# A change to a kernel

A Trainium2 kernel in raw Bass. Each change is traced through the code before it is run; then its result is given, and at the end why.

## The inputs

From the reference program:

~~~python
kernel_name = 'mk_adaln_ffn_d1_seqx_r4_f74301'
_drawn_inputs = setup_inputs
def setup_inputs(seed: int=0):
    np.random.seed(seed)
    _w = jnp.asarray
    def _rec_inputs():
        import jax
        import jax.numpy as jnp
        _rk = jax.random.key(seed)
        x = -1.394e-06 + 0.9999 * jax.random.normal(jax.random.fold_in(_rk, 1), (16, 256, 512), jnp.float32)
        _lenS = 256 - jax.random.randint(jax.random.fold_in(_rk, 7), (16,), 0, max(1, 256 // 4) + 1, jnp.int32)
        _lenS2 = 256 - jax.random.randint(jax.random.fold_in(_rk, 8), (16,), 0, max(1, 256 // 4) + 1, jnp.int32)
        cond_2048 = -0.00499425 + 1.0058 * jax.random.normal(jax.random.fold_in(_rk, 11), (16, 512), jnp.float32)
        return (x, cond_2048)
    x, cond_2048 = _rec_inputs()
    def _L0_cond_setup():
        import jax, jax.numpy as jnp
        import numpy as np
        B, T, D = (16, 128, 512)
        key = jax.random.key(seed)
        k0, k1, k2, k3 = jax.random.split(key, 4)
        scale = 1.0 / np.sqrt(D)
        return {'initial_state': jax.random.normal(k0, (B, D), jnp.float32), 'inputs': jax.random.normal(k1, (B, T, D), jnp.float32), 'W_ih': jax.random.normal(k2, (D, 3 * D), jnp.float32) * scale, 'W_hh': jax.random.normal(k3, (D, 3 * D), jnp.float32) * scale, 'b_ih': jnp.zeros((3 * D,), jnp.float32), 'b_hh': jnp.zeros((3 * D,), jnp.float32)}
    _L0_cond_all = _L0_cond_setup()
    _L0_cond_in = {k: v for k, v in _L0_cond_all.items() if k in ('W_ih', 'W_hh', 'b_ih', 'b_hh')}
    del _L0_cond_all
    def _L0_ffn_setup():
        import jax, jax.numpy as jnp
        import numpy as np
        IN_F, OUT_F = (512, 512)
        N_EXPERTS, RANK, TOP_K = (8, 128, 2)
        key = jax.random.key(seed)
        k_x, k_r, k_a, k_b = jax.random.split(key, 4)
        hidden_states = jax.random.normal(k_x, (4, 1024, IN_F), dtype=jnp.float32)
        router_w = jax.random.normal(k_r, (IN_F, N_EXPERTS), dtype=jnp.float32) * IN_F ** (-0.5)
        Wa = jax.random.normal(k_a, (N_EXPERTS, IN_F, RANK), dtype=jnp.float32) * IN_F ** (-0.5)
        Wb = jax.random.normal(k_b, (N_EXPERTS, RANK, OUT_F), dtype=jnp.float32) * RANK ** (-0.5)
        return {'hidden_states': hidden_states, 'router_w': router_w, 'Wa': Wa, 'Wb': Wb}
    _L0_ffn_all = _L0_ffn_setup()
    _L0_ffn_in = {k: v for k, v in _L0_ffn_all.items() if k in ('router_w', 'Wa', 'Wb')}
    del _L0_ffn_all
    return {'x': x, 'cond_2048': cond_2048, 'L0_cond_W_ih': _L0_cond_in['W_ih'], 'L0_cond_W_hh': _L0_cond_in['W_hh'], 'L0_cond_b_ih': _L0_cond_in['b_ih'], 'L0_cond_b_hh': _L0_cond_in['b_hh'], 'L0_ffn_router_w': _L0_ffn_in['router_w'], 'L0_ffn_Wa': _L0_ffn_in['Wa'], 'L0_ffn_Wb': _L0_ffn_in['Wb']}
def setup_inputs(seed=0):
    import zlib
    import numpy as np
    out = dict(_drawn_inputs(seed))
    spreads = {'L0_cond_b_ih': (0.0, 0.1), 'L0_cond_b_hh': (0.0, 0.1)}
    factors = {}
    for name, (base, spread) in spreads.items():
        noise = np.random.default_rng([zlib.crc32(name.encode()), seed]).standard_normal(out[name].shape)
        drawn = base * np.exp(spread * noise) if base else spread * noise
        out[name] = jnp.asarray(drawn.astype(out[name].dtype))
    for name, factor in factors.items():
        out[name] = (out[name] * factor).astype(out[name].dtype)
    return out
~~~

## The kernel

This version passes the check below. Parts that the changes do not touch are left out, as marked.

~~~python
from contextlib import ExitStack
import concourse.bass as bass
from concourse import mybir
F32 = mybir.dt.float32
F16 = mybir.dt.float16
BF16 = mybir.dt.bfloat16
U32 = mybir.dt.uint32
ALU = mybir.AluOpType
ACT = mybir.ActivationFunctionType
P = 128
PART_SCALE = 128.0
PROD_SCALE = PART_SCALE * PART_SCALE
TERMS = ((0, 0), (0, 1), (1, 0))
NORM_FLOOR = 1e-12
HN, RG, ZG = 0, 1, 2
def wait(eng, sem, value):
    if value > 0:
        eng.wait_ge(sem, value)
def gru_moe_kernel(nc, x, cond, W_ih, W_hh, b_ih, b_hh, router_w, Wa, Wb, out):
    B, T, D = x.shape
    NE, _, R = Wa.shape
# ... lines 22 to 28 stand in the diff
    assert B * 2 == 32 and R == P and D == K * P and K == 4 and NE == S == 8
    x_blocks = x.rearrange("b (n t) d -> n t b d", t=S)
    out_blocks = out.rearrange("b (n t) d -> n t b d", t=S)
    with ExitStack() as ctx:
        def sb(name, shape, dt=F32):
            return ctx.enter_context(nc.sbuf_tensor(name, shape, dt))
        def ps(name, shape):
            return ctx.enter_context(nc.psum_tensor(name, shape, F32))
        def sem(name):
            return ctx.enter_context(nc.semaphore(name))
        whh32 = sb("whh32", [P, K, 3, K, P])
        wih32 = sb("wih32", [P, K, 3, D])
        ih_place = wih32[:, :, :, :].rearrange("p k g n -> p (k g n)")
        hh_place = whh32[:, :, :, :, :].rearrange("p k g j c -> p (k g j c)")
        wb32 = ih_place[:, 0:NE * D].rearrange("p (e n) -> p e n", e=NE)
        wa32 = [place[:, n0:n0 + 2 * NE * R].rearrange("p (k e r) -> p k e r", k=2, e=NE)[:, k, :, :]
# ... lines 45 to 62 stand in the diff
        expert_no = sb("expert_no", [P, NE])
        col_less_row = sb("col_less_row", [P, P])
        ident = sb("ident", [P, P])
        XIN, XS = 5, 3
        cond_sb = sb("cond_sb", [P, P])
        cond_t = sb("cond_t", [P, K, 32])
        xin = sb("xin", [P, XIN, D])
# ... lines 70 to 76 stand in the diff
        hist = sb("hist", [P, HB, K, S, B])
        tr = sb("tr", [P, 3 * K, 32])
        pre = sb("pre", [P, 3, K, B])
        rr = sb("rr", [P, K * B])
        zz = sb("zz", [P, K, B])
        omz = sb("omz", [P, K * B])
        rhn = sb("rhn", [P, K, B])
        npre = sb("npre", [P, K, B])
# ... lines 85 to 87 left out
        hf = sb("hf", [P, 2, K, P], F16)
# ... lines 89 to 104 left out
        y = sb("y", [P, YB, 2, P], F16)
        acc = sb("acc", [P, D])
        outb = sb("outb", [P, D])
        gates = ps("gates", [P, 4 * P])
        zbank = ps("zbank", [P, 4 * P])
        pairs = [ps(f"pairs{i}", [P, 4 * P]) for i in range(2)]
# ... lines 111 to 122 stand in the diff
            return ybanks[m % 2]
        def o_at(m):
            return (nbank, obank)[m % 2] if m < LEFT else last_o[(m - LEFT) % len(last_o)]
# ... lines 126 to 133 stand in the diff
        whh_loaded = [sem(f"whh{k}_loaded") for k in range(K)]
        wih_loaded = [sem(f"wih{k}_loaded") for k in range(K)]
        wa_loaded = [[sem(f"wa{half}{k}_loaded") for k in range(K)] for half in range(2)]
        wb_loaded = [sem(f"wb{e}_loaded") for e in range(NE)]
# ... lines 138 to 141 left out
        first_loaded = [sem(f"first{b}_loaded") for b in range(FIRST)]
# ... lines 143 to 148 left out
        xlo_ready = sem("xlo_ready")
        x_turned = [sem(f"x{i}_turned") for i in range(2)]
# ... lines 151 to 158 stand in the diff
        rh_turned = sem("rh_turned")
        r_summed = sem("r_summed")
        hn_summed = sem("hn_summed")
        z_turned = sem("z_turned")
# ... lines 163 to 171 left out
        both_parts_ready = sem("both_parts_ready")
        hf_ready = sem("hf_ready")
        sq_ready = sem("sq_ready")
        sq_step = sem("sq_step")
        logits_done = sem("logits_done")
# ... lines 177 to 184 left out
        y_done = sem("y_done")
        yhi_ready = sem("yhi_ready")
        y32_ready = sem("y32_ready")
        ylo_ready = sem("ylo_ready")
        o_done = sem("o_done")
        acc_done = sem("acc_done")
# ... lines 191 to 194 left out
        def upper_half(part):
            return sqs[:, part, :].bitcast(BF16).rearrange("p (c h) -> p c h", h=2)[:, :, 1]
# ... lines 197 to 210 stand in the diff
                parts = [whh[:, p, k, :, col * P:(col + 1) * P] for p in range(2)]
                SPLITS.append((whh_loaded[k], 16, src, parts[0], [(src, parts[0], parts[1])]))
        for k in range(K):
            split_ih(k)
        N_IH_SPLITS = len(SPLITS)
# ... lines 216 to 220 left out
        def split_wa(half):
            for k in range(K):
                src = wa32[k][:, half_of(half), :]
                parts = [wa[:, p, k, half_of(half), :] for p in range(2)]
                SPLITS.append((wa_loaded[half][k], 16, src, parts[0], [(src, parts[0], parts[1])]))
        def split_wb(e):
            src = wb32[:, e, :]
# ... lines 228 to 246 left out
        def _(sp):
# ... lines 248 to 253 left out
            def turn_x(b, part, half):
                ks = slice(half * K // 2, (half + 1) * K // 2)
# ... lines 256 to 264 left out
            def load_late(i):
                if i < 2 * K:
                    half, k = i // K, i % K
                    if i == K // 2:
                        sp.wait_ge(weights_split, splits_before(N_GRU_SPLITS))
                    sp.dma_start(wa32[k][:, half_of(half), :], Wa[half_of(half)].rearrange("e (p k) r -> k p e r", k=K)[k]
                                 ).then_inc(wa_loaded[half][k], 16)
                else:
                    e = i - 2 * K
                    sp.dma_start(wb32[:, e, :], Wb[e]).then_inc(wb_loaded[e], 16)
            def beside(n):
                i, s = n // S, n % S
                sp.wait_ge(h_ready, n + 1)
                if LEAD + n < 2 * K + NE:
# ... lines 279 to 281 left out
                if 1 <= i and i + 2 < NB:
                    b = i + 2
# ... lines 284 to 290 stand in the diff
                    if s == 4:
                        sp.wait_ge(xlo_begun, b + 1 - FIRST)
                        turn_x(b, 1, 0)
                    if s == 7:
                        sp.wait_ge(xlo_ready, b + 1)
                        turn_x(b, 1, 1)
                if 1 <= i and i + 3 < NB and s in (2, 3):
                    load_x(i + 3, s - 2)
                if 2 <= i and s in (5, 6):
                    store(i - 2, s - 5)
            sp.wait_ge(consts_ready, 2)
# ... lines 302 to 311 stand in the diff
            for b in (1, 2):
                sp.wait_ge(whh_loaded[b], 16)
                load_first(b)
            sp.wait_ge(weights_split, splits_before(N_IH_SPLITS))
# ... lines 316 to 321 left out
            sp.wait_ge(acc_done, T)
            sp.dma_start(out_blocks[NB - 1, :, :, 0:D // 2], outb[:, 0:D // 2]).then_inc(out_sent, 16)
            sp.wait_ge(out_sent, 32 * (NB - 1) + 16)
            sp.wait_ge(last_half_sent, 16)
        @block.gpsimd
        def _(pool):
            nc.gpsimd.memset(cond_sb[:, :], 0.0).then_inc(consts_ready, 1)
            nc.gpsimd.memset(bias_h[:, :, :], 0.0)
            nc.gpsimd.memset(bias_i[:, :, :], 0.0).then_inc(consts_ready, 1)
# ... lines 331 to 350 left out
            def split_x(b, half, n):
                of = slice(half * D // 2, (half + 1) * D // 2)
                pool.wait_ge(xhi_ready, b + 1)
                pool.wait_ge(x_scaled, b - 2)
# ... lines 355 to 368 stand in the diff
                wait(pool, logits_done, f)
# ... lines 370 to 375 stand in the diff
                pool.wait_ge(yhi_ready, m + 1)
                pool.wait_ge(y32_ready, m + 1)
                wait(pool, o_done, m - YB + 1)
                nc.gpsimd.tensor_tensor(y[:, m % YB, 1, :], y32[:, m % 2, :], y[:, m % YB, 0, :], ALU.subtract
                                        ).then_inc(ylo_ready, 1)
            def invert_norm(f):
# ... lines 382 to 386 left out
                wait(pool, wt_ready, f)
                nc.gpsimd.tensor_tensor(rnorm[:, :], normf[:, :], root_pow[:, :], ALU.pow).then_inc(rnorm_step, 1)
            def gaps(f):
                pool.wait_ge(top_step, f * TOP_STEPS + 1)
                wait(pool, wt_ready, f)
# ... lines 392 to 396 left out
                wait(pool, comb_ready, f)
                for t in range(2):
                    nc.gpsimd.tensor_scalar(pick[:, t, :], expert_no[:, :], top_no[:, t:t + 1], 1 / PROD_SCALE,
                                            ALU.is_equal, ALU.mult).then_inc(pick_ready, 1)
            def combine(f):
                pool.wait_ge(pick_ready, 2 * (f + 1))
                pool.wait_ge(wt_ready, f + 1)
                wait(pool, comb_ready, f)
                nc.gpsimd.tensor_scalar(second[:, :], pick[:, 1, :], wt[:, 1:2], None, ALU.mult
                                        ).then_inc(second_ready, 1)
            def prepare_state():
                pool.wait_ge(cond_turned, 1)
                nc.gpsimd.tensor_scalar(hist[:, past(-1), :, S - 1, :], cond_t[:, :, 0:B], PART_SCALE, None, ALU.mult
                                        ).then_inc(h_ready, 1)
# ... lines 411 to 440 stand in the diff
                for part in range(2):
                    less_upper_half(NB - 1, part)
                for m in range(LAST, T):
                    low_y(m)
                    if m == LAST + 1:
                        invert_norm(NB - 1)
# ... lines 447 to 453 left out
        def _(act):
            for k in range(K):
                if k == 2:
                    act.dma_start(xin[:, 0, :], x_blocks[0]).then_inc(first_loaded[0], 16)
                act.dma_start(wih32[:, k, :, :].rearrange("p g n -> p (g n)"), W_ih[k * P:(k + 1) * P, :]
                              ).then_inc(wih_loaded[k], 16)
            def split_weights(n):
                loaded, count, src, hi, _ = SPLITS[n]
# ... lines 462 to 467 left out
            def split_x(b):
                act.wait_ge(xin_loaded[b % 2], 32 * ((b - FIRST) // 2 + 1))
                wait(act, x_turned[b % 2], 64 * ((b - FIRST) // 2))
                nc.scalar.activation(xh[:, b % 2, 0, :], xin[:, b % XIN, :], ACT.Copy, scale=PART_SCALE
                                     ).then_inc(xhi_ready, 1)
            def scale_x(b):
                wait(act, xlo_ready, b)
                nc.scalar.activation(x128[:, :], xin[:, b % XIN, :], ACT.Copy, scale=PART_SCALE).then_inc(x_scaled, 1)
            def seed(n):
                q = n % 2
                act.wait_ge(pair_done, n // 2 + 1)
                wait(act, rh_turned, n)
                nc.scalar.activation(gates[:, 0:2 * P], pairs[n // 2 % 2][:, 0:2 * P], ACT.Copy,
                                     scale=step_rows[:, q:q + 1]).then_inc(seeded, 1)
            def seed_z(n):
# ... lines 483 to 502 stand in the diff
                                     ).then_inc(both_parts_ready, 1)
            def gru_step(n):
                act.wait_ge(r_summed, n + 1)
                nc.scalar.activation(rr[:, :], pre[:, RG, :, :].rearrange("p k b -> p (k b)"), ACT.Sigmoid,
                                     scale=1 / PROD_SCALE).then_inc(r_ready, 1)
# ... lines 508 to 511 left out
                nc.scalar.activation(zz[:, :, :].rearrange("p k b -> p (k b)"), zpre, ACT.Sigmoid,
                                     scale=1 / PROD_SCALE).then_inc(z_ready, 1)
                nc.scalar.activation(omz[:, :], zpre, ACT.Sigmoid, scale=-1 / PROD_SCALE)
                act.wait_ge(npre_ready, n + 1)
                nc.scalar.activation(nn[:, :], npre[:, :, :].rearrange("p k b -> p (k b)"), ACT.Tanh,
                                     scale=1 / PROD_SCALE).then_inc(n_ready, 1)
# ... lines 518 to 520 left out
            def square(f):
                wait(act, sq_step, (f - 1) * SQ_STEPS + 1)
                act.wait_ge(h_ready, (f + 1) * S + 1)
                nc.scalar.activation(sq[:, :], hist[:, f % HB, :, :, :].rearrange("p k s b -> p (k s b)"), ACT.Square
                                     ).then_inc(sq_ready, 1)
            def gather_states(f, part):
                act.wait_ge(both_parts_ready, 2 * ((f + 1) * S + 1))
                wait(act, logits_done, f)
                nc.scalar.activation(hf[:, part, :, :].rearrange("p k (s b) -> p (k s) b", b=B),
                                     hparts[:, f % HB, :, :, part * B:(part + 1) * B].rearrange(
                                         "p k s b -> p (k s) b"), ACT.Copy).then_inc(hf_ready, 1)
            def read_router(f):
                act.wait_ge(logits_done, f + 1)
                wait(act, top_step, f * TOP_STEPS)
                wait(act, rnorm_step, f * RN_STEPS)
                nc.scalar.activation(router[:, :], router_bank(f)[:, P:P + NE + 1], ACT.Copy).then_inc(router_read, 1)
            def weigh(f):
                act.wait_ge(rnorm_step, (f + 1) * RN_STEPS)
                act.wait_ge(gap_ready, 3 * f + 2)
                wait(act, comb_ready, f)
                nc.scalar.activation(wt[:, :], gap[:, :], ACT.Sigmoid, scale=rnorm[:, :]).then_inc(wt_ready, 1)
            def split_y(m):
                act.wait_ge(y_done, m + 1)
                wait(act, o_done, m - YB + 1)
                nc.scalar.activation(y[:, m % YB, 0, :], y_at(m)[:, 0:P], ACT.Copy, scale=1 / PART_SCALE
                                     ).then_inc(yhi_ready, 1)
                wait(act, ylo_ready, m - 1)
# ... lines 548 to 564 stand in the diff
                    scale_x(i + 2)
                if n == 0:
                    split_first(2)
# ... lines 568 to 574 stand in the diff
                    split_y(m)
                    if m == LAST + 1:
                        read_router(NB - 1)
                    if m == LAST + 2:
                        weigh(NB - 1)
                act.wait_ge(last_half_done, 1)
                act.dma_start(out_blocks[NB - 1, :, :, D // 2:D], outb[:, D // 2:D]).then_inc(last_half_sent, 16)
            act.wait_ge(consts_ready, 4)
            nc.scalar.activation(table_use[:, :], ones[:, :], ACT.Sigmoid)
            for n in range(N_GRU_SPLITS):
# ... lines 585 to 587 left out
                if n == N_IH_SPLITS:
                    keep_biases()
# ... lines 590 to 602 stand in the diff
                copy_high(n)
                beside(n)
            last_experts()
        @block.vector
        def _(dve):
            def split_first(b):
                hi, lo = [xs[:, b, part, :, :].rearrange("p k t -> p (k t)") for part in range(2)]
                dve.wait_ge(xhi_ready, b + 1)
                nc.vector.scalar_tensor_tensor(out=lo, in0=first_banks[b][:, :], scalar=PART_SCALE, in1=hi,
                                               op0=ALU.mult, op1=ALU.subtract).then_inc(xlo_ready, 1)
# ... lines 613 to 628 left out
            def gru_step(n):
# ... lines 630 to 633 left out
                nc.vector.tensor_tensor(pre[:, RG, :, :], tr[:, RG * K:(RG + 1) * K, 0:B],
                                        tr[:, RG * K:(RG + 1) * K, B:2 * B], ALU.add).then_inc(r_summed, 1)
# ... lines 636 to 638 left out
                nc.vector.tensor_tensor(pre[:, HN, :, :], tr[:, HN * K:(HN + 1) * K, 0:B],
                                        tr[:, HN * K:(HN + 1) * K, B:2 * B], ALU.add).then_inc(hn_summed, 1)
                dve.wait_ge(z_turned, n + 1)
                nc.vector.tensor_tensor(pre[:, ZG, :, :], tr[:, 2 * K:3 * K, 0:B], tr[:, 2 * K:3 * K, B:2 * B],
                                        ALU.add).then_inc(z_summed, 1)
                dve.wait_ge(hn_summed, n + 1)
# ... lines 645 to 654 stand in the diff
                dve.wait_ge(n_ready, n + 1)
                nc.vector.scalar_tensor_tensor(out=u[:, :], in0=nn[:, :], scalar=PART_SCALE, in1=omz[:, :],
                                               op0=ALU.mult, op1=ALU.mult).then_inc(u_ready, 1)
                dve.wait_ge(u_ready, n + 1)
                uu = u[:, :].rearrange("p (k b) -> p k b", b=B)
# ... lines 660 to 665 stand in the diff
                nc.vector.max(top[:, :], router[:, 0:NE]).then_inc(top_step, 1)
                dve.wait_ge(top_step, f * TOP_STEPS + 1)
                nc.vector.max_index(top_at[:, :], top[:, :], router[:, 0:NE]).then_inc(top_step, 1)
            def add_expert(m):
                f, e = m // NE, m % NE
                dve.wait_ge(o_done, m + 1)
                if e == NE - 1:
                    wait(dve, out_sent, 32 * f)
                wait(dve, acc_done, m)
                if e == 0:
                    dve.wait_ge(second_ready, f + 1)
                    nc.vector.scalar_tensor_tensor(out=comb[:, :], in0=pick[:, 0, :], scalar=wt[:, 0:1],
                                                   in1=second[:, :], op0=ALU.mult, op1=ALU.add).then_inc(comb_ready, 1)
                    dve.wait_ge(comb_ready, f + 1)
                if m == T - 1:
                    for n0 in (0, D // 2):
                        of = slice(n0, n0 + D // 2)
                        nc.vector.scalar_tensor_tensor(out=outb[:, of], in0=o_at(m)[:, of], scalar=comb[:, e:e + 1],
                                                       in1=acc[:, of], op0=ALU.mult, op1=ALU.add
                                                       ).then_inc(last_half_done if n0 else acc_done, 1)
                    return
                nc.vector.scalar_tensor_tensor(out=(outb if e == NE - 1 else acc)[:, :], in0=o_at(m)[:, :],
                                               scalar=comb[:, e:e + 1],
                                               in1=(xin[:, f % XIN, :] if e == 0 else acc[:, :]),
# ... lines 690 to 695 stand in the diff
                    rank_experts(i - 1)
                if n < FIRST - 1:
                    split_first(n + 1)
                if 0 <= n - 1 < len(SPLITS) - N_GRU_SPLITS:
# ... lines 700 to 705 left out
            for n in range(N_GRU_SPLITS):
                split_weights(n)
                if n == 8:
                    split_first(0)
                if n == 8:
# ... lines 711 to 716 stand in the diff
            last_experts()
        @block.tensor
        def _(pe):
# ... lines 720 to 725 left out
            def product(held, out, lhsT, rhs, start, stop, cols=P, col0=0):
                if held:
                    return matmul_held(out, lhsT, rhs, cols, col0, start, stop)
                return nc.tensor.matmul(out, lhsT, rhs, start=start, stop=stop, skip_group_check=True)
            def turned(b, k, part):
# ... lines 731 to 738 stand in the diff
                mm.then_inc(first_turned, 1)
            def wait_turned(b):
                if b < FIRST:
# ... lines 742 to 792 stand in the diff
                pe.wait_ge(z_seeded, 1)
                pe.wait_ge(both_parts_ready, 2)
                sides = ((gates, slice(0, 2 * P), rh_done), (zbank, slice(2 * P, 3 * P), z_done))
                for pw in range(2):
                    for k in range(K):
# ... lines 798 to 801 left out
                        for bank, cols, done in sides:
                            for j in range(K):
                                mm = nc.tensor.matmul(bank[32 * j:32 * j + 32, 0:cols.stop - cols.start],
                                                      (st if pw else prior)[:, k, :], whh[:, pw, k, j, cols],
                                                      start=False, stop=(pw == 1 and k == K - 1), skip_group_check=True)
                            if pw == 1 and k == K - 1:
                                mm.then_inc(done, 1)
            def state_part(n):
# ... lines 810 to 816 left out
                pe.wait_ge(both_parts_ready, 2 * (n + 1))
                for k in range(K):
                    for j in range(K):
                        mm = nc.tensor.matmul(gates[32 * j:32 * j + 32, 0:2 * P], prior[:, k, :],
                                              whh[:, 0, k, j, 0:2 * P], start=False, stop=(k == K - 1),
                                              skip_group_check=True)
                mm.then_inc(rh_done, 1)
                pe.wait_ge(z_seeded, n + 1)
                for k in range(K):
                    for pw in range(2):
                        for j in range(K):
                            mm = product(pw == 1, zbank[32 * j:32 * j + 32, 0:P], prior[:, k, :],
                                         whh[:, pw, k, j, 2 * P:3 * P], False, pw == 1 and k == K - 1, 2 * B, 32 * j)
                mm.then_inc(z_done, 1)
            def route(f):
                bank = router_bank(f)
                if f == 0:
                    pe.wait_ge(weights_split, splits_before(N_RW_SPLITS))
# ... lines 835 to 842 stand in the diff
                    nc.tensor.matmul(bank[:, P + NE:P + NE + 1], upper_half(part), ones_bf[:, :],
                                     start=(part == 0), stop=(part == 2), skip_group_check=True)
                pe.wait_ge(hf_ready, 2 * (f + 1))
                n = 0
                for k in range(K):
                    for ph, pw in TERMS:
                        mm = product((ph, pw) == (0, 1), bank[:, P:P + NE], hf[:, ph, k, :], rw[:, pw, k, :], n == 0,
# ... lines 850 to 870 stand in the diff
                if m - LEFT in FROM_PAIRS:
                    pe.wait_ge(seeded, T)
                    pe.wait_ge(z_seeded, T)
                elif m - LEFT == FROM_OBANK:
                    pe.wait_ge(acc_done, LEFT)
                elif m - LEFT == FROM_GATES:
                    pe.wait_ge(rh_turned, T)
                elif m - LEFT == FROM_ZBANK:
                    pe.wait_ge(z_turned, T)
                elif m > LEFT:
                    pe.wait_ge(acc_done, m - len(last_o) + 1)
                else:
                    wait(pe, acc_done, m - 1)
            def expert_up(m):
                pe.wait_ge(ylo_ready, m + 1)
                wait_sum_bank(m)
                for n, (ph, pw) in enumerate(TERMS):
# ... lines 888 to 899 stand in the diff
                    for g in range(4):
                        rows = slice(32 * g, 32 * g + 32)
# ... lines 902 to 926 stand in the diff
                expert_up(LEFT)
                expert_up(LEFT + 1)
                for m in range(LAST, T):
                    expert_down(m)
# ... lines 931 to 937 left out
            for g, n_cols in ((gates, 2), (zbank, 1)):
                for c in range(n_cols):
                    mm = nc.tensor.matmul(g[:, c * P:(c + 1) * P], zeros, zeros, start=(c == 0), stop=(c == n_cols - 1),
                                          skip_group_check=True)
                mm.then_inc(primed, 1)
            pe.wait_ge(ident_step, 2)
            turn_first(0)
            put_first_biases()
# ... lines 946 to 958 stand in the diff
            last_experts()
_INS = ['x', 'cond_2048', 'L0_cond_W_ih', 'L0_cond_W_hh', 'L0_cond_b_ih', 'L0_cond_b_hh', 'L0_ffn_router_w',
        'L0_ffn_Wa', 'L0_ffn_Wb']
def kernel(**inputs):
# ... lines 963 to 967 left out
    for name in _INS:
        a = np.ascontiguousarray(inputs[name])
        arrays[f"in_{name}"] = a
        args.append(nc.dram_tensor(f"in_{name}", a.shape, mybir.dt.from_np(a.dtype), kind="ExternalInput").ap())
    shape = inputs['x'].shape
    args.append(nc.dram_tensor("out_0", shape, F32, kind="ExternalOutput").ap())
    gru_moe_kernel(nc, *args)
    return run_bass_kernel_spmd(nc, [arrays], core_ids=[0]).results[0]["out_0"]
~~~

## The check

Each version is built for the chip and then run in the instruction-level simulator with its race detector on. The run must end, and the outputs must be finite and agree with the reference within bounds. A version can fail by a data race, a semaphore race, a deadlock, NaN or inf, wrong values, a read of memory that it has not written, or a refusal by the build. The simulator fills memory that was never written with NaN and refuses most reads of bytes that still belong to an earlier tile.

## Change 1, to the kernel above

~~~diff
--- before.py
+++ after.py
@@ -22,7 +22,10 @@
     K = D // P
     S = P // B
     NB = T // S
-    DOWN, UP, ADD = S + 1, S + 4, S + 4
+    DOWN = (11, 11, 12, 13, 15, 15, 16, 17)
+    UP = (12, 13, 14, 14, 16, 17, 18, 18)
+    FIRST_UNITS = (3, 6, 5)
+    ADD = S + 4
     YB = 6
     AHEAD = 3
     FIRST = 3
@@ -45,18 +48,15 @@
                 for place, n0 in ((ih_place, NE * D), (hh_place, 0)) for k in range(2)]
         rw32 = sb("rw32", [P, K, NE])
         whh = sb("whh", [P, 2, K, K, 3 * P], F16)
-        wx = sb("wx", [P, 2, K, K, 2 * P], F16)
-        win = sb("win", [P, 2, K, K, P], F16)
+        wx = sb("wx", [P, 2, K, K, 3 * P], F16)
         wa = sb("wa", [P, 2, K, NE, R], F16)
         wb = sb("wb", [P, 2, NE, D], F16)
         rw = sb("rw", [P, 2, K, NE], F16)
-        bias_h = sb("bias_h", [P, 3, P])
-        bias_i = sb("bias_i", [P, 2, P])
-        bias_sums = sb("bias_sums", [P, 2 * P])
+        bias_h = sb("bias_h", [P, 4, P])
+        bias_i = sb("bias_i", [P, 3, P])
+        bias_sums = sb("bias_sums", [P, 3 * P])
         spread_rows = sb("spread_rows", [P, P])
         step_rows = sb("step_rows", [P, 2])
-        bias_n = sb("bias_n", [P, K])
-        bias_n_scaled = sb("bias_n_scaled", [P, K])
         ones = sb("ones", [P, 1])
         root_pow = sb("root_pow", [P, 1])
         table_use = sb("table_use", [P, 1])
@@ -70,7 +70,7 @@
         x128 = sb("x128", [P, D])
         xh = sb("xh", [P, 2, 2, D], F16)
         xs = sb("xs", [P, XS, 2, K, P], F16)
-        gi_n = sb("gi_n", [P, 2, K, P])
+        gi_n = sb("gi_n", [P, 2, K, 32])
         HB = 3
         st = sb("st", [P, K, 32], F16)
         hparts = sb("hparts", [P, HB, K, S, 32], F16)
@@ -111,12 +111,16 @@
         nbank = ps("nbank", [P, 4 * P])
         ybanks = [ps(f"ybank{i}", [P, 4 * P]) for i in range(2)]
         obank = ps("obank", [P, 4 * P])
-        LAST, LEFT = T - S, T - UP
+        LAST, LEFT = T - S, T - ADD
         last_o = pairs + [obank, gates, zbank]
         FROM_PAIRS, FROM_OBANK, FROM_GATES, FROM_ZBANK = (0, 1), 2, 3, 4
         first_banks = [obank, ybanks[0], obank]
-        def n_at(b, m):
-            return (ybanks[1], zbank, nbank, obank)[m] if b == 0 else nbank
+        def downs_at(n):
+            if n >= T - 3:
+                return ((LEFT - 1, LEFT), (LEFT + 1,), (LEFT + 2, LEFT + 3))[n - T + 3]
+            return [n - DOWN[e] + e for e in range(NE) if DOWN[e] % S == n % S and n >= DOWN[e]]
+        def ups_at(n):
+            return [n - UP[e] + e for e in range(NE) if UP[e] % S == n % S and n >= UP[e]]
         def router_bank(f):
             return ybanks[1] if f < NB - 1 else nbank
         def y_at(m):
@@ -126,8 +130,6 @@
         consts_ready = sem("consts_ready")
         cond_loaded = sem("cond_loaded")
         bias_loaded = sem("bias_loaded")
-        bias_n_loaded = sem("bias_n_loaded")
-        bias_n_ready = sem("bias_n_ready")
         bias_done = sem("bias_done")
         bias_kept = sem("bias_kept")
         bias_put = sem("bias_put")
@@ -151,8 +153,7 @@
         pair_done = sem("pair_done")
         primed = sem("primed")
         seeded = sem("seeded")
-        gi_done = sem("gi_done")
-        gi_ready = sem("gi_ready")
+        n_turned = sem("n_turned")
         z_seeded = sem("z_seeded")
         rh_done = sem("rh_done")
         z_done = sem("z_done")
@@ -197,14 +198,10 @@
         SQ_STEPS, TOP_STEPS, RN_STEPS = 4, 2, 2
         SPLITS = []
         def split_ih(k):
-            for g in range(2):
+            for g in range(3):
                 src = wih32[:, k, g, :].rearrange("p (j c) -> p j c", j=K)
                 parts = [wx[:, p, k, :, g * P:(g + 1) * P] for p in range(2)]
                 SPLITS.append((wih_loaded[k], 16, src, parts[0], [(src, parts[0], parts[1])]))
-            src = wih32[:, k, 2, :]
-            parts = [win[:, p, k, :, :] for p in range(2)]
-            src = src.rearrange("p (q m) -> p m q", m=K)
-            SPLITS.append((wih_loaded[k], 16, src, parts[0], [(src, parts[0], parts[1])]))
         def split_hh(k):
             for g, col in ((0, RG), (1, ZG), (2, HN)):
                 src = whh32[:, k, g, :, :]
@@ -284,7 +281,6 @@
                     if s == 0:
                         sp.wait_ge(xhi_ready, b + 1)
                         wait(sp, pair_done, S // 2 * (b - XS + 1))
-                        wait(sp, gi_done, K * (b - XS + 1))
                         turn_x(b, 0, 0)
                     if s == 1:
                         turn_x(b, 0, 1)
@@ -302,10 +298,9 @@
             groups = "(g j c) -> j g c"
             sp.dma_start(bias_h[0:P:32, HN, :], b_hh[2 * D:3 * D].rearrange("(j c) -> j c", j=K)).then_inc(bias_loaded, 16)
             sp.dma_start(bias_h[0:P:32, RG:ZG + 1, :], b_hh[0:2 * D].rearrange(groups, g=2, j=K)).then_inc(bias_loaded, 16)
-            sp.dma_start(bias_i[0:P:32, :, :], b_ih[0:2 * D].rearrange(groups, g=2, j=K)).then_inc(bias_loaded, 16)
+            sp.dma_start(bias_i[0:P:32, :, :], b_ih.rearrange(groups, g=3, j=K)).then_inc(bias_loaded, 16)
             for j in range(K):
                 sp.dma_start(cond_sb[32 * j:32 * j + B, :], cond[:, j * P:(j + 1) * P]).then_inc(cond_loaded, 16)
-            sp.dma_start(bias_n[:, :], b_ih[2 * D:3 * D].rearrange("(p k) -> p k", k=K)).then_inc(bias_n_loaded, 16)
             for k in range(K):
                 load_hh(k)
             sp.dma_start(rw32[:, :, :], router_w.rearrange("(p k) e -> p k e", k=K)).then_inc(rw_loaded, 16)
@@ -355,14 +350,10 @@
                 pool.wait_ge(both_parts_ready, 2 * (n + 2))
                 low = nc.gpsimd.tensor_tensor(xh[:, b % 2, 1, of], x128[:, of], xh[:, b % 2, 0, of], ALU.subtract)
                 low.then_inc(xlo_ready if half else xlo_begun, 1)
-            def gather_states(f, part):
-                pool.wait_ge(both_parts_ready, 2 * ((f + 1) * S + 2))
-                wait(pool, logits_done, f)
-                nc.gpsimd.tensor_copy(hf[:, part, :, :].rearrange("p k (s b) -> p (k s) b", b=B),
-                                      hparts[:, f % HB, :, :, part * B:(part + 1) * B].rearrange(
-                                          "p k s b -> p (k s) b")).then_inc(hf_ready, 1)
             def fold_squares(f):
                 pool.wait_ge(sq_ready, f + 1)
+                if f < NB - 1:
+                    pool.wait_ge(both_parts_ready, 2 * ((f + 1) * S + 2))
                 nc.gpsimd.tensor_tensor(sq2[:, :], sq[:, 0:2 * P], sq[:, 2 * P:4 * P], ALU.add).then_inc(sq_step, 1)
             def add_squares(f):
                 pool.wait_ge(sq_step, f * SQ_STEPS + 1)
@@ -370,6 +361,8 @@
                 nc.gpsimd.tensor_tensor(sqs[:, 0, :], sq2[:, 0:P], sq2[:, P:2 * P], ALU.add).then_inc(sq_step, 1)
             def less_upper_half(f, part):
                 pool.wait_ge(sq_step, f * SQ_STEPS + 2 + part)
+                if f < NB - 1:
+                    pool.wait_ge(both_parts_ready, 2 * ((f + 1) * S + 3 + part))
                 nc.gpsimd.tensor_tensor(sqs[:, part + 1, :], sqs[:, part, :], upper_half(part), ALU.subtract
                                         ).then_inc(sq_step, 1)
             def low_y(m):
@@ -411,30 +404,24 @@
                 pool.wait_ge(h_ready, 1)
                 pool.wait_ge(primed, 2)
                 nc.gpsimd.tensor_copy(st[:, :, 0:B], hist[:, past(-1), :, S - 1, :]).then_inc(hhi_ready, 1)
-                pool.wait_ge(bias_n_loaded, 16)
-                nc.gpsimd.tensor_scalar(bias_n_scaled[:, :], bias_n[:, :], PROD_SCALE, None, ALU.mult
-                                        ).then_inc(bias_n_ready, 1)
             prepare_state()
             def beside(n):
                 i, s = n // S, n % S
                 if s == 0 and 1 <= i:
-                    for part in range(2):
-                        gather_states(i - 1, part)
                     fold_squares(i - 1)
                     add_squares(i - 1)
-                    for part in range(2):
-                        less_upper_half(i - 1, part)
-                if s in (2, 5) and 1 <= i and i + 2 < NB:
-                    split_x(i + 2, s // 3, n)
+                if s in (1, 2) and 1 <= i:
+                    less_upper_half(i - 1, s - 1)
                 if s == 3 and 1 <= i:
                     invert_norm(i - 1)
-                if s % 2 and 0 <= n - DOWN:
-                    low_y(n - DOWN)
-                    low_y(n - DOWN + 1)
+                if s == 4 and 1 <= i:
+                    combine(i - 1)
+                if s in (4, 6) and 1 <= i and i + 2 < NB:
+                    split_x(i + 2, s // 6, n)
+                for m in (downs_at(n - 1) + downs_at(n) if s == 1 else [] if s == 0 else downs_at(n)):
+                    low_y(m)
                 if s == 3 and 1 <= i:
                     gaps(i - 1)
-                if s == 4 and 1 <= i:
-                    combine(i - 1)
             def last_experts():
                 fold_squares(NB - 1)
                 add_squares(NB - 1)
@@ -483,20 +470,15 @@
                 q = n % 2
                 act.wait_ge(pair_done, n // 2 + 1)
                 wait(act, z_turned, n)
-                if n == 0:
-                    act.wait_ge(gi_ready, 2)
                 nc.scalar.activation(zbank[:, 0:P], pairs[n // 2 % 2][:, 2 * P:3 * P], ACT.Copy,
                                      scale=step_rows[:, q:q + 1]).then_inc(z_seeded, 1)
             def keep_biases():
                 act.wait_ge(bias_done, 1)
-                nc.scalar.activation(bias_sums[:, :], pairs[1][:, P:3 * P], ACT.Copy).then_inc(bias_kept, 1)
+                nc.scalar.activation(bias_sums[:, :], pairs[1][:, P:4 * P], ACT.Copy).then_inc(bias_kept, 1)
             def put_biases(p):
                 act.wait_ge(z_seeded, 2 * (p - 1))
-                nc.scalar.activation(pairs[p % 2][:, P:3 * P], bias_sums[:, :], ACT.Copy).then_inc(bias_put, 1)
-            def add_gi_bias(b, m):
-                act.wait_ge(gi_done, K * b + m + 1)
-                nc.scalar.activation(gi_n[:, b % 2, m, :], n_at(b, m)[:, 0:P], ACT.Identity,
-                                     bias=bias_n_scaled[:, m:m + 1]).then_inc(gi_ready, 1)
+                act.wait_ge(n_turned, p - 1)
+                nc.scalar.activation(pairs[p % 2][:, P:4 * P], bias_sums[:, :], ACT.Copy).then_inc(bias_put, 1)
             def copy_high(n):
                 act.wait_ge(hhi_ready, n + 2)
                 nc.scalar.activation(hparts[:, past(n), :, n % S, 0:B], st[:, :, 0:B], ACT.Copy
@@ -548,17 +530,16 @@
                 nc.scalar.activation(y32[:, m % 2, :], y_at(m)[:, 0:P], ACT.Copy, scale=1 / PART_SCALE).then_inc(y32_ready, 1)
             def beside(n):
                 i, s = n // S, n % S
-                if s % 2 and 0 <= n - DOWN:
-                    split_y(n - DOWN)
-                    split_y(n - DOWN + 1)
                 if s % 2 == 0 and n + 4 < T:
                     put_biases(n // 2 + 2)
-                if s % 2 and i + 1 < NB:
-                    add_gi_bias(i + 1, s // 2)
+                if s == 7:
+                    square(i)
+                for m in downs_at(n):
+                    split_y(m)
+                if s in (0, 1) and 1 <= i:
+                    gather_states(i - 1, s)
                 if s == 3 and 1 <= i:
                     weigh(i - 1)
-                if s == 0 and 1 <= i:
-                    square(i - 1)
                 if s == SPLIT_AT and i + 3 < NB:
                     split_x(i + 3)
                 if s == SCALE_AT and 1 <= i and i + 2 < NB:
@@ -568,7 +549,6 @@
                 if 0 <= n < len(SPLITS) - N_GRU_SPLITS:
                     split_weights(N_GRU_SPLITS + n)
             def last_experts():
-                square(NB - 1)
                 for part in range(2):
                     gather_states(NB - 1, part)
                 for m in range(LAST, T):
@@ -590,13 +570,8 @@
                     copy_high(-1)
                     act.wait_ge(consts_ready, N_CONST)
                 if n == N_IH_SPLITS + 3:
-                    act.wait_ge(bias_n_ready, 1)
-                    add_gi_bias(0, 0)
-                    add_gi_bias(0, 1)
                     seed(0)
                     seed_z(0)
-            add_gi_bias(0, 2)
-            add_gi_bias(0, 3)
             split_first(1)
             for n in range(T):
                 gru_step(n)
@@ -645,10 +620,9 @@
                 dve.wait_ge(r_ready, n + 1)
                 nc.vector.tensor_tensor(rhn[:, :, :].rearrange("p k b -> p (k b)"), rr[:, :],
                                         pre[:, HN, :, :].rearrange("p k b -> p (k b)"), ALU.mult).then_inc(rhn_ready, 1)
-                if n % S == 0:
-                    dve.wait_ge(gi_ready, K * (n // S + 1))
+                dve.wait_ge(n_turned, n // 2 + 1)
                 dve.wait_ge(rhn_ready, n + 1)
-                nc.vector.tensor_tensor(npre[:, :, :], rhn[:, :, :], gi_n[:, n // S % 2, :, n % S * B:(n % S + 1) * B],
+                nc.vector.tensor_tensor(npre[:, :, :], rhn[:, :, :], gi_n[:, n // 2 % 2, :, n % 2 * B:(n % 2 + 1) * B],
                                         ALU.add).then_inc(npre_ready, 1)
                 dve.wait_ge(z_ready, n + 1)
                 nc.vector.tensor_tensor(v[:, :, :], zz[:, :, :], hist[:, past(n - 1), :, (n - 1) % S, :], ALU.mult)
@@ -660,6 +634,11 @@
                 nc.vector.tensor_tensor(st[:, :, 0:B], uu, v[:, :, :], ALU.add).then_inc(hhi_ready, 1)
                 nc.vector.tensor_tensor(hist[:, past(n), :, n % S, :], uu, v[:, :, :], ALU.add).then_inc(h_ready, 1)
                 high_low(n)
+            def turn_n(p, seeds):
+                dve.wait_ge(pair_done, p + 1)
+                wait(dve, z_seeded, seeds)
+                nc.vector.transpose(gi_n[:, p % 2, :, :], pairs[p % 2][:, 3 * P:4 * P].rearrange("p (c k) -> p k c", k=K)
+                                    ).then_inc(n_turned, 1)
             def rank_experts(f):
                 dve.wait_ge(router_read, f + 1)
                 wait(dve, gap_ready, 3 * f)
@@ -690,6 +669,8 @@
                                                op0=ALU.mult, op1=ALU.add).then_inc(acc_done, 1)
             def beside(n):
                 i, s = n // S, n % S
+                if s in (0, 2, 5, 6) and n // 2 + 1 < T // 2:
+                    turn_n(n // 2 + 1, n + 2 if s == 5 else 0)
                 if 0 <= n - ADD < T:
                     add_expert(n - ADD)
                 if s == 3 and 1 <= i <= NB:
@@ -711,6 +692,7 @@
                     turn_state()
                 if n == N_IH_SPLITS:
                     low_state()
+            turn_n(0, 0)
             for n in range(T):
                 gru_step(n)
                 beside(n)
@@ -731,8 +713,6 @@
                 return xs[:, b % XS, part, k, :]
             def turn_first(b):
                 pe.wait_ge(first_loaded[b], 16)
-                if b == 2:
-                    pe.wait_ge(gi_ready, K)
                 for k in range(K):
                     mm = nc.tensor.transpose(first_banks[b][:, k * P:(k + 1) * P], xin[:, b, k * P:(k + 1) * P],
                                              ident[:, :])
@@ -742,51 +722,34 @@
                     pe.wait_ge(xlo_ready, b + 1)
                 else:
                     pe.wait_ge(x_turned[b % 2], 64 * ((b - FIRST) // 2 + 1))
-            def pair_part(p, ks):
+            def pair_part(p, units):
                 bank, b, t0 = pairs[p % 2], 2 * p // S, 2 * p % S * B
-                if 0 in ks:
+                if 0 in units:
                     if p == 1:
                         pe.wait_ge(bias_kept, 1)
                     wait(pe, bias_put, p - 1)
                     wait_turned(b)
-                for k in ks:
-                    for ph, pw in TERMS:
-                        for j in range(K):
-                            mm = product((ph, pw) == (0, 1), bank[32 * j:32 * j + 32, P:3 * P],
-                                         turned(b, k, ph)[:, t0:t0 + 2 * B], wx[:, pw, k, j, :], False, k == K - 1,
-                                         2 * B, 32 * j)
-                if K - 1 in ks:
+                for unit in units:
+                    k, (ph, pw) = unit // len(TERMS), TERMS[unit % len(TERMS)]
+                    for j in range(K):
+                        mm = product((ph, pw) == (0, 1) and unit > units[0], bank[32 * j:32 * j + 32, P:4 * P],
+                                     turned(b, k, ph)[:, t0:t0 + 2 * B], wx[:, pw, k, j, :], False,
+                                     unit == K * len(TERMS) - 1, 2 * B, 32 * j)
+                if K * len(TERMS) - 1 in units:
                     mm.then_inc(pair_done, 1)
             def put_first_biases():
                 pe.wait_ge(bias_loaded, 16 * 3)
                 for bank in pairs:
-                    nc.tensor.matmul(bank[:, 0:3 * P], spread_rows[:, :],
+                    nc.tensor.matmul(bank[:, 0:4 * P], spread_rows[:, :],
                                      bias_h[:, :, :].rearrange("p g c -> p (g c)"), start=True, stop=False,
                                      skip_group_check=True)
-                    mm = nc.tensor.matmul(bank[:, P:3 * P], spread_rows[:, :],
+                    mm = nc.tensor.matmul(bank[:, P:4 * P], spread_rows[:, :],
                                           bias_i[:, :, :].rearrange("p g c -> p (g c)"), start=False, stop=True,
                                           skip_group_check=True)
                 mm.then_inc(bias_done, 1)
-            def n_part(b, m, n):
-                for i in range(len(TERMS) * K):
-                    k, (pw, ph) = i // len(TERMS), TERMS[i % len(TERMS)]
-                    if i == 0:
-                        wait_turned(b)
-                        pe.wait_ge(gi_ready, K * b + m)
-                        wait(pe, acc_done, n - UP)
-                    mm = product((pw, ph) == (0, 1), n_at(b, m)[:, 0:P], win[:, pw, k, m, :], turned(b, k, ph),
-                                 i == 0, i == 11)
-                mm.then_inc(gi_done, 1)
             def first_parts(k):
                 pe.wait_ge(weights_split, splits_before(3 * (k + 1)))
-                for m in range(K):
-                    for ph, pw in TERMS:
-                        mm = nc.tensor.matmul(n_at(0, m)[:, 0:P], win[:, pw, k, m, :], turned(0, k, ph),
-                                              start=(m != 1 and k == 0 and (ph, pw) == TERMS[0]), stop=(k == K - 1),
-                                              skip_group_check=True)
-                    if k == K - 1:
-                        mm.then_inc(gi_done, 1)
-                pair_part(0, (k,))
+                pair_part(0, range(3 * k, 3 * k + 3))
             def first_state_part():
                 prior = hparts[:, past(-1), :, S - 1, :]
                 pe.wait_ge(seeded, 1)
@@ -835,8 +798,8 @@
                 if f == NB - 1:
                     pe.wait_ge(acc_done, LEFT - 1)
                 else:
-                    pe.wait_ge(yhi_ready, f * NE + 2)
-                    pe.wait_ge(y32_ready, f * NE + 2)
+                    wait(pe, yhi_ready, f * NE)
+                    wait(pe, y32_ready, f * NE)
                 wait(pe, router_read, f)
                 pe.wait_ge(sq_step, (f + 1) * SQ_STEPS)
                 for part in range(3):
@@ -850,21 +813,36 @@
                                      n == 3 * K - 1)
                         n += 1
                 mm.then_inc(logits_done, 1)
-            def expert_down(m):
+            def wait_first_product(m):
                 f, e = m // NE, m % NE
                 wait(pe, yhi_ready, m - 1)
                 wait(pe, y32_ready, m - 1)
-                if e == 3 and f < NB - 1:
+                if e == 1 and f < NB - 1:
                     pe.wait_ge(router_read, f + 1)
                 if e == 0:
                     pe.wait_ge(both_parts_ready, 2 * ((f + 1) * S + 1))
                 if m in wa_split_at:
                     pe.wait_ge(weights_split, splits_before(wa_split_at[m]))
+            def expert_down(m):
+                f, e = m // NE, m % NE
+                wait_first_product(m)
                 n = 0
                 for k in range(K):
                     for pw, ph in TERMS:
                         mm = product((pw, ph) == (0, 1), y_at(m)[:, 0:P], wa[:, pw, k, e, :],
                                      hparts[:, f % HB, k, :, ph * B:(ph + 1) * B], n == 0, n == 3 * K - 1)
+                        n += 1
+                mm.then_inc(y_done, 1)
+            def expert_down_by_ranks(m):
+                f, e = m // NE, m % NE
+                wait_first_product(m)
+                n = 0
+                for k in range(K):
+                    for pw, ph in TERMS:
+                        for g in range(4):
+                            of = slice(32 * g, 32 * g + 32)
+                            mm = product((pw, ph) == (0, 1), y_at(m)[of, 0:P], wa[:, pw, k, e, of],
+                                         hparts[:, f % HB, k, :, ph * B:(ph + 1) * B], n == 0, n == 3 * K - 1, 32, 32 * g)
                         n += 1
                 mm.then_inc(y_done, 1)
             def wait_sum_bank(m):
@@ -888,12 +866,9 @@
                     mm = product((ph, pw) == (0, 1), o_at(m)[:, :], y[:, m % YB, ph, :], wb[:, pw, m % NE, :],
                                  n == 0, n == 2)
                 mm.then_inc(o_done, 1)
-            def expert_up_by_tokens(m, n):
-                i, s = (n - 1) // S, (n - 1) % S
+            def expert_up_by_tokens(m):
                 pe.wait_ge(ylo_ready, m + 1)
                 wait_sum_bank(m)
-                if o_at(m) is nbank and i + 1 < NB:
-                    pe.wait_ge(gi_ready, K * (i + 1) + s // 2 + 1)
                 if m in wb_split_at:
                     pe.wait_ge(weights_split, splits_before(wb_split_at[m]))
                 for t, (ph, pw) in enumerate(TERMS):
@@ -902,25 +877,23 @@
                         mm = product((ph, pw) == (0, 1), o_at(m)[rows, :], y[:, m % YB, ph, rows], wb[:, pw, m % NE, :],
                                      t == 0, t == 2, 32, 32 * g)
                 mm.then_inc(o_done, 1)
-            def pair_ahead(n, ks):
+            def pair_ahead(n):
                 if n + AHEAD < T:
-                    pair_part((n + AHEAD) // 2, ks)
+                    first = FIRST_UNITS[0 if n % S in (3, 4) else 2 if n % S in (7, 0) else 1]
+                    pair_part((n + AHEAD) // 2, range(first) if n % 2 else range(first if n else 6, K * len(TERMS)))
             def wide_step(n):
                 i, s = n // S, n % S
-                pair_ahead(n, (0,))
                 if s == 3 and 1 <= i:
                     route(i - 1)
-                if 0 <= n - DOWN:
-                    expert_down(n - DOWN)
-                if i + 1 < NB:
-                    n_part(i + 1, s // 2, n)
-                if 0 <= n - DOWN:
-                    expert_down(n - DOWN + 1)
+                for m in downs_at(n):
+                    expert_down(m)
+                pair_ahead(n)
             def grouped_step(n):
-                pair_ahead(n, (2, 3) if n == 0 else (1, 2, 3))
-                if 0 <= n - UP:
-                    expert_up_by_tokens(n - UP, n)
-                    expert_up_by_tokens(n - UP + 1, n)
+                pair_ahead(n)
+                for m in downs_at(n):
+                    expert_down_by_ranks(m)
+                for m in ups_at(n):
+                    expert_up_by_tokens(m)
                 if n == 0:
                     turn_first(2)
             def last_experts():
@@ -946,13 +919,13 @@
             wait_turned(0)
             for k in range(K):
                 first_parts(k)
-            pair_part(1, (0, 1))
+            pair_part(1, range(6))
             turn_first(1)
             first_state_part()
             grouped_step(0)
             for n in range(1, T):
                 state_part(n)
-                if n % 2:
+                if n % S in (3, 7):
                     wide_step(n)
                 else:
                     grouped_step(n)
~~~

### Trace

1. Hunks in order.
- Constants: `DOWN`, `UP` become tuples; `FIRST_UNITS`, `ADD = S + 4`.
- SBUF: `wx` widens to 3P, `win`, `bias_n*` go, `bias_h` [P,4,P], `bias_i` [P,3,P], `bias_sums` 3P, `gi_n` [P,2,K,32].
- `LEFT = T - ADD`; `n_at` goes; `downs_at`, `ups_at` arrive.
- Semaphores `bias_n_*`, `gi_done`, `gi_ready` go; `n_turned` arrives.
- `split_ih`: three groups into `wx`.
- SP: `gi_done` wait and `bias_n` load go; `bias_i` loads three groups.
- Pool: `gather_states` goes; new `both_parts_ready` waits; `beside` reordered.
- ACT: biases over `P:4*P`; `square`, `gather_states`, `split_y` moved.
- DVE: `turn_n` transposes `pairs[..][:, 3P:4P]` into `gi_n`.
- PE: `pair_part` by units; `route` waits; `expert_down_by_ranks`; new step schedule.

2. Numbers: T=256, S=8, NB=32, K=4, B=16, LAST=248, LEFT=244, SQ_STEPS=4. `wx` gains the bytes `win` gave up.

3. Expert schedule. By s: s=3 gives e0, e1; s=4 e2; s=5 e3; s=7 e4, e5; s=0 e6; s=1 e7. n=11 gives m=0,1; n=17 gives 7; n=19 gives 8,9. n=251 gives 240,241; n=252 gives 242; the tail gives (243,244), (245), (246,247), and `last_experts` starts at 248. Each m appears once, in order. Pool at s=1 takes `downs_at(n-1)+downs_at(n)`, so e6 is not lost.
Ups: n=12 m0, 13 m1, 14 m2,3, 16 m4, 17 m5, 18 m6,7; none falls on wide steps s=3,7. n=252 gives 240, 253 gives 241, 254 gives 242,243; `expert_up(LEFT)` continues at 244. Each up is at or before `add_expert(n - 12)`: m0 at 12, m4 at 16, m5 at 17.

4. Up against add. `wait(pe, acc_done, m - 1)` needs add m-2. Up m7 at n=18 needs add 5, issued in DVE `beside(17)`; up m3 at n=14 needs add 1 from `beside(13)`. Neither depends on later PE work. Slot `y[m % 6]`: `split_y(m)` waits `o_done >= m-5`; m=247 at n=255 needs 242, and 244 ups are issued by n=254.

5. Pair units. Odd n does `range(first)`, n+1 does `range(first, 12)` of pair (n+3)//2. n=1,2: first 6, pair 2. n=3,4: first 3, pair 3. n=7,8: first 5, pair 5. n=0: `range(6, 12)` after `pair_part(1, range(6))`. n=251,252 finish pair 127. `unit > units[0]` keeps a held product from opening a chunk (unit 1 is never first anyway for 0, 3, 5, 6). `pair_done` rises once per pair.

6. Deadlock through `turn_n`? Pair p finishes on PE at step 2p-2, after `state_part(2p-2)`. DVE turns p at n=0→1, 2→2, 5→3, 6→4, 8→5; p=127 at n=253. All are at or after 2p-2, and `gru_step(n)` waits `n_turned >= n//2+1` (initial `turn_n(0,0)` gives 1): n=6 needs 4, given by the turn at n=5. `put_biases(p)` at n=2p-4 waits `n_turned >= p-1`, the turn of p-2, long issued. At n=5 the turn waits `z_seeded >= 7`, the seed for step 6. The call site of `seed_z(n+1)` in ACT `gru_step` (lines 508-511, 518-520) is left out; since `state_part(6)` needs it and it needs only `z_turned >= 6`, ACT issues it without DVE `beside(5)` finishing unless placed after `split_y`, which depends on PE only.

7. PSUM bank sharing of `turn_n` with ACT. The Trainium skill, "PSUM — Partial Sum Buffer", states that ScalarE and VectorE reads of one bank and quadrant collide even at disjoint columns. Turn at n=5 reads `pairs[1]` (p=3); `seed(6)` and `seed_z(6)` read the same bank; `z_seeded >= 7` puts the turn after them if `seed(6)` precedes `seed_z(6)` on ACT. The next readers, `seed(7)`, wait `rh_turned >= 7`, a DVE step after the turn. Turn at n=0 (p=1, `seeds=0`): ACT's reads of `pairs[1]` are `seed(2)`, waiting `rh_turned >= 2`, after the turn in DVE order; `keep_biases` is ahead of the PE's pair 1 through `bias_kept`. Turn at n=6 (p=4, bank 0): `put_biases(4)` precedes via `bias_put` and `pair_done`; `seed(8)` waits `rh_turned >= 8`.

8. Initial `turn_n(0, 0)` reads `pairs[0]` after `pair_done >= 1`, with `seeds=0`, so no `z_seeded` wait. ACT runs `seed(0)` and `seed_z(0)` at split index N_IH_SPLITS+3 = 15, also after only `pair_done >= 1`. Is there an order? DVE reaches the turn after its whole `split_weights` loop, whose later entries subtract the high parts ACT writes after index 15 (N_GRU_SPLITS exceeds 15: 12 ih plus 12 hh splits). The waits sit in left-out lines, but `lo = src - hi` needs ACT's increment for a later split, which follows `seed_z(0)` in ACT's in-order queue. `seed(1)` reads `pairs[0]` after `rh_turned >= 1`, in DVE `gru_step(0)`, behind the turn. Ordered both sides.

9. `gi_n` reuse. Turn of p+2 overwrites slot p%2. Turn p=3 at `beside(5)` overwrites pair 1, last read at step 3. Turn p=4 at `beside(6)` overwrites slot 0, pair 2, read at steps 4,5. Turn p=1 at n=0 writes slot 1. Same engine, with `npre_ready` chains between.

10. Layout of n. `wx[:, pw, k, j, 2P:3P]` holds W_ih column 2D+128j+q; the bank holds row 32j+(step,batch), column q. View `(c k) -> k c` gives q=4c+k; the 32×32 block transpose puts it at partition 32j+c, index k, so feature 128j+4c+k = 4p+k. The removed `win` used `(q m)` and `bias_n` used `(p k)`: the same 4p+k. Columns are 2 steps × 16, matching `n % 2 * B`. Bias: `bias_h[:,3,:]` is zeroed by the whole-tile memset, `bias_i` group 2 lands in 3P:4P through `spread_rows`, N=512 fits one bank. The old scale PROD_SCALE on `bias_n` is now whatever `spread_rows` carries for r and z; its setup is left out. The DVE transpose from PSUM with a strided input is a read of fp32 into SBUF, which the engine permits.

11. `route(f)` at n=8f+11 writes `ybanks[1]`. The last odd m there is 8f-1 (n=8f+9); `yhi_ready`, `y32_ready >= 8f` cover it. Then e1 writes that bank after `router_read >= f+1`. `read_router`'s call site is left out; it needs `logits_done`, issued on PE before e0. At the tail `acc_done >= LEFT-1` stands as before.

12. `square(i)` at s=7 waits `h_ready >= 8i+9`, given by step 8i+7 plus the initial one; `sq_step >= 4(f-1)+1` guards `sq`. For i=31 it runs at n=255, replacing the removed call. `fold_squares` waits `both_parts_ready >= 2(n+2)` at n=8(f+1), met after step n. `hf_ready` counts two per f from ACT at s=0,1, ahead of s=3; `logits_done >= f` guards `hf`.

13. `hparts` slot f%3 is now read until e7 at n=8f+17; it is rewritten from step 8f+24. PE order and `state_part` chains separate them. `xs` reuse keeps the `pair_done` wait, for what is now its only reader on PE.

14. Removed waits. `gi_ready` guarded `obank`, `zbank`, `nbank`, `ybanks[1]` for n products that no longer exist. `turn_first(2)` rewrites `obank`, read by DVE `split_first(0)`: PE passed `wait_turned(0)` (`xlo_ready >= 1`), which follows the ACT read via `xhi_ready`. Pool order: `combine` at s=4 needs `wt_ready` from `weigh` at s=3, which needs `gaps` at s=3; `gaps` follows `low_y` of e0, e1, whose `split_y` precede `weigh` on ACT, so no cycle. `split_x` halves at s=4,6: SP waits `xlo_begun` at s=4 and `xlo_ready` at s=7; the position of SCALE_AT is not printed.

15. No printed line shows a certain fault. The riskiest new access is `turn_n` reading a `pairs` bank beside ACT's seeds, closed by `wait(dve, z_seeded, seeds)` and `wait(act, rh_turned, n)`. The forecast is a pass, with a bank race the likeliest alternative.

Verdict before the run: it passes the check (chance of passing: 66 in 100).

### Result

The version passed the check. It also gave the right result on a Trainium2 chip.

## Why change 1 passed

A near version failed with a data race:

~~~text
PsumBankConflict: PSUM bank conflict (core 0): DVE READ(pairs1) and the earlier Activation READ(pairs1) both use PSUM bank 3, partitions 0-31, and nothing orders them: the earlier instruction is Activation instruction #86 and engine DVE is only synchronized with Activation instructions through #84.
Prior Instruction I-3262 : ACT Activation wait:S[z_turned]>=6 out=[dt.float32@zbank_set:[[512, 128], [1, 128]]] in=[dt.float32@pairs1_set+256:[[512, 128], [1, 128]], 0, dt.float32@step_rows_set:[[2, 128], [1, 1]], 0] func=ActivationFunctionType.Copy  update:S[z_seeded]++1
[cut]
~~~

From that version to this one:

~~~diff
--- before.py
+++ after.py
@@ -635,6 +635,7 @@
                 nc.vector.tensor_tensor(hist[:, past(n), :, n % S, :], uu, v[:, :, :], ALU.add).then_inc(h_ready, 1)
                 high_low(n)
-            def turn_n(p):
+            def turn_n(p, seeds):
                 dve.wait_ge(pair_done, p + 1)
+                wait(dve, z_seeded, seeds)
                 nc.vector.transpose(gi_n[:, p % 2, :, :], pairs[p % 2][:, 3 * P:4 * P].rearrange("p (c k) -> p k c", k=K)
                                     ).then_inc(n_turned, 1)
@@ -670,5 +671,5 @@
                 i, s = n // S, n % S
                 if s in (0, 2, 5, 6) and n // 2 + 1 < T // 2:
-                    turn_n(n // 2 + 1)
+                    turn_n(n // 2 + 1, n + 2 if s == 5 else 0)
                 if 0 <= n - ADD < T:
                     add_expert(n - ADD)
@@ -692,5 +693,5 @@
                 if n == N_IH_SPLITS:
                     low_state()
-            turn_n(0)
+            turn_n(0, 0)
             for n in range(T):
                 gru_step(n)
~~~

The riskiest new access is `turn_n`, a VectorE read of `pairs[p % 2][:, 3 * P:4 * P]` in a bank that ScalarE's `seed` and `seed_z` also read. The rule comes from the Trainium skill, "PSUM — Partial Sum Buffer": two engines on one bank and quadrant collide, reads against reads and disjoint columns included. The message agrees.

At s = 0, 2, 6, pair p is turned at n = 2p−2. Its first seeds wait `rh_turned` and `z_turned` >= 2p, counts that belong to step 2p−1, behind the turn. At s = 5 the turn is a step late: at n = 5 it reads pair 3 in `pairs[1]`, while `seed_z(6)` needs only `z_turned >= 6` and `pair_done >= 4`.

`wait(dve, z_seeded, seeds)` with `n + 2 if s == 5` closes this: `z_seeded >= 7` is the increment of `seed_z(6)`.

The near version lacks that wait. I-3262 waits `z_turned>=6`, reads `pairs1_set+256` (column 2P), writes `zbank` and increments `z_seeded`, so it is `seed_z(6)`. The DVE read is not named; it is likely `turn_n(3)`. DVE was ordered only through ScalarE #84, and the seed is #86. The near version on a chip: not run.

The trace in hindsight. Two remarks in step 6 are false, though its conclusion holds: `seed_z(6)` does not need "only `z_turned >= 6`", since it also waits `pair_done >= 4`, and `split_y` does not depend "on PE only", since it also waits `ylo_ready >= m - 1`, which Pool raises in `low_y`. Step 7 decided it: it named the turn at n = 5, `seed_z(6)` and `z_seeded >= 7`, the access and wait that the message points to. Steps 6, 7, 8, 10, 11 and 14 rested on left-out lines: the call sites of `seed_z` and `read_router`, `seed(6)` preceding `seed_z(6)`, DVE's `split_weights` waits, the scale in `spread_rows`, and `SCALE_AT`. The pass settles the ordering doubts for the race detector; right values, also on the chip, settle the layout and bias scale of step 10. Step 7 did not check the turn at n = 2.

To carry over. When a change adds a VectorE read of a PSUM bank that ScalarE also reads, even at other columns, list ScalarE's nearest accesses before and after for each step offset in the schedule, and find a semaphore for both sides. An offset that breaks the pattern, as s = 5 does here, needs its own check.
